# A change to a kernel

A Trainium2 kernel in raw Bass. Each change is traced through the code before it is run; then its result is given, and at the end why.

## The inputs

From the reference program:

~~~python
kernel_name = 'mk_conv_preact_d1_conv_nhwc384_839e98'
_drawn_inputs = setup_inputs
def setup_inputs(seed: int = 0):
    np.random.seed(seed)
    _w = jnp.asarray
    def _rec_inputs():
        import jax
        import jax.numpy as jnp
        _gk = jax.random.key(seed)
        x = -0.000357 + 1 * jax.random.normal(jax.random.fold_in(_gk, 1), (16, 56, 56, 384), jnp.float32)
        return x
    x = _rec_inputs()
    def _L0_conv_setup():
        import jax, jax.numpy as jnp
        import numpy as np
        WS = 7
        HEADS = 12
        HEAD_DIM = 32
        EMBED = 384
        SHIFTED = True
        DISP = WS // 2
        N = WS * WS
        NEG = float('-inf')
        def _shift_masks():
            ul = np.zeros((N, N), np.float32)
            ul[-DISP * WS:, :-DISP * WS] = NEG
            ul[:-DISP * WS, -DISP * WS:] = NEG
            lr = np.zeros((WS, WS, WS, WS), np.float32)
            lr[:, -DISP:, :, :-DISP] = NEG
            lr[:, :-DISP, :, -DISP:] = NEG
            lr = lr.reshape(N, N)
            return (ul, lr)
        def _rel_indices():
            idx = np.array([[x, y] for x in range(WS) for y in range(WS)])
            rel = idx[None, :, :] - idx[:, None, :] + WS - 1
            return rel
        key = jax.random.key(seed)
        k1, k2, k3, k4, k5 = jax.random.split(key, 5)
        B, H, W = (16, 56, 56)
        x = jax.random.normal(k1, (B, H, W, EMBED), jnp.float32)
        w_qkv = jax.random.normal(k2, (3 * HEADS * HEAD_DIM, EMBED), jnp.float32) * 0.02
        pos_emb = jax.random.normal(k3, (2 * WS - 1, 2 * WS - 1), jnp.float32)
        w_out = jax.random.normal(k4, (EMBED, HEADS * HEAD_DIM), jnp.float32) * 0.02
        b_out = jax.random.normal(k5, (EMBED,), jnp.float32) * 0.02
        return {'x': x, 'w_qkv': w_qkv, 'pos_emb': pos_emb, 'w_out': w_out, 'b_out': b_out}
    _L0_conv_all = _L0_conv_setup()
    _L0_conv_in = {k: v for k, v in _L0_conv_all.items() if k in ('w_qkv', 'pos_emb', 'w_out', 'b_out', )}
    del _L0_conv_all
    return {
        "x": x,
        "L0_conv_w_qkv": _L0_conv_in["w_qkv"],
        "L0_conv_pos_emb": _L0_conv_in["pos_emb"],
        "L0_conv_w_out": _L0_conv_in["w_out"],
        "L0_conv_b_out": _L0_conv_in["b_out"],
    }
def setup_inputs(seed=0):
    import zlib
    import numpy as np
    out = dict(_drawn_inputs(seed))
    spreads = {}
    factors = {'L0_conv_b_out': 2.851}
    for name, (base, spread) in spreads.items():
        noise = np.random.default_rng([zlib.crc32(name.encode()), seed]).standard_normal(out[name].shape)
        drawn = base * np.exp(spread * noise) if base else spread * noise
        out[name] = jnp.asarray(drawn.astype(out[name].dtype))
    for name, factor in factors.items():
        out[name] = (out[name] * factor).astype(out[name].dtype)
    return out
~~~

## The kernel

This version passes the check below. Parts that the changes do not touch are left out, as marked.

~~~python
from contextlib import ExitStack
from dataclasses import dataclass
import numpy as np
import concourse.bass as bass
from concourse import mybir
B, H, W, C = 16, 56, 56, 384
WS, HEADS, HD = 7, 12, 32
DISP = WS // 2
N = WS * WS
NW = W // WS
ROWS = B * (H // WS)
PAIRS = NW // 2
PT = 2 * N
RT = NW * N
HH = HEADS // 2
PAD = 64
KC = C // 128
GROUPS = 32
GC = C // GROUPS
EPS = 1e-5
TALL = WS - DISP
BIG = 1e30
SP_, SLABS, ST = 112, 4, 7
HALVES = 2 * SLABS
IMG_ROWS = H // WS
LAST = ROWS // 2 - 1
CONSTS = [("ident", 128), ("perm_in", 2 * PT), ("perm_out", 128), ("flip", 128), ("mask_rows", 512),
          ("picks", 128), ("patterns", 128), ("mask", 4 * N), ("eye", N), ("window", 2), ("own_head", HH),
          ("group", KC * GROUPS), ("mean_of", 128), ("ones", 128)]
CONST_AT, _at = {}, 0
for _name, _n in CONSTS:
    CONST_AT[_name] = (_at, _at + _n)
    _at += _n
CONST_COLS = _at
BIAS_ROWS, MASK_ROWS, MAX_ROWS = (0, 64), (49, 50, 51, 125, 126), (52, 113)
def place(kind, r, wc):
    if kind == 0:
        return r * 2 * WS + wc
    return wc * TALL + r if r < TALL else 2 * WS * TALL + wc * DISP + (r - TALL)
def constants():
    t = {n: np.zeros((128, k), np.float32) for n, k in CONSTS}
    t["ident"][:] = np.eye(128)
    pin = t["perm_in"].reshape(128, 2, PT)
    pout = t["perm_out"]
    for kind in range(2):
        for r in range(WS):
            for wc in range(2 * WS):
                w, c = divmod(wc, WS)
                pin[place(kind, r, wc), kind, w * N + r * WS + c] = 1
                pout[w * PAD + r * WS + c, place(0, r, wc)] = 1
    pads = [w * PAD + i for w in range(2) for i in range(N, PAD)]
    for n, p in enumerate(pads):
        pout[p, PT + n] = 1
    tok = np.arange(N)
    low, right = tok // WS >= TALL, tok % WS >= TALL
    for w in range(2):
        t["flip"][N - 1 - tok, w * PAD + tok] = 1
        t["eye"][w * PAD + tok, tok] = 1
        t["window"][w * PAD:(w + 1) * PAD, w] = 1
    for at in BIAS_ROWS:
        t["picks"][tok, at + N - 1 - tok] = 1
    for row, pattern in zip(MASK_ROWS, (np.ones(N), right, ~right, low, ~low)):
        t["patterns"][:N, row] = BIG * pattern
    t["own_head"][:] = 1
    for at in MAX_ROWS:
        for w in range(2):
            t["own_head"][at + w * HH:at + (w + 1) * HH] = np.eye(HH)
    rows = t["mask_rows"].reshape(128, 4, 2, PAD)
    mask = t["mask"].reshape(2, PAD, 4, N)
    m = MASK_ROWS
    for bottom in range(2):
        for edge in range(2):
            kind = 2 * bottom + edge
            rows[m[0], kind, :, N:] = -1
            for at in MAX_ROWS:
                for w in range(2):
                    rows[at + w * HH:at + (w + 1) * HH, kind, w, :] = -1
            if edge:
                rows[m[1], kind, 1, :N] = -1.0 * ~right
                rows[m[2], kind, 1, :N] = -1.0 * right
                mask[1, :N, kind] -= BIG * (right[:, None] != right[None, :])
            if bottom:
                rows[m[3], kind, :, :N] = -1.0 * ~low
                rows[m[4], kind, :, :N] = -1.0 * low
                mask[:, :N, kind] -= BIG * (low[:, None] != low[None, :])
    ch = np.arange(C).reshape(KC, 128).T
    t["group"][:] = (ch[:, :, None] // GC == np.arange(GROUPS)).reshape(128, -1)
    t["mean_of"][:] = 1.0 / (SP_ * HALVES)
    t["ones"][:] = 1.0
    return np.concatenate([t[n] for n, _ in CONSTS], axis=1)
def need(eng, sem, value):
    if isinstance(value, int) and value <= 0:
        return
    eng.wait_ge(sem, value)
FILL = [([("q", 0)], [("k", 0)], [("q", 1)]),
        ([("k", 1)], [("q", 2), ("x", 0)], [("k", 2), ("x", 1)]),
        ([("v", 0)], [("x", 2)], [("v", 1)]),
        ([("v", 2)], [], [("v", 3)])]
ROW_UNITS = [u for parts in FILL for part in parts for u in part]
STAT_KINDS = ("mean", "var")
FZ_MEAN, FZ_SPREAD, FZ = 6, 8, 21
MEAN_STEPS, ROOT_STEPS = FZ_SPREAD - 2, FZ - FZ_SPREAD - 1
BS_MADE, SC_MADE = 13, 17
LEAD = 4
BN_SPREAD, BN_EARLY = [7, 3, 1, 5, 7, 3, 1, 5], [11, 8, 5, 8, 0, 0, 0, 0]
PARTS = IMG_ROWS // 2
STAT_PART = PARTS - 2
@dataclass(frozen=True)
class Tick:
    image: object
    part: int
    @property
    def n(self):
        return self.image * PARTS + self.part
    @property
    def known(self):
        return isinstance(self.image, int)
    @property
    def first(self):
        return self.known and self.n == 0
    @property
    def last(self):
        return self.known and self.n == LAST
    @property
    def measures(self):
        return not (self.known and self.image == B - 1)
    @property
    def finishes(self):
        return self.part == STAT_PART and self.measures
    @property
    def back(self):
        return Tick(self.image, self.part - 1) if self.part else Tick(self.image - 1, PARTS - 1)
    @property
    def ahead_image(self):
        return self.image + (self.part + 1) // PARTS
CHUNKS, OVER, SHARE = RT // 128, RT % 128, 128 // (RT % 128)
IN_IMAGE = H // WS
XB, XB_AHEAD, BIAS_AHEAD = 8, 6, 2
STEPS = PAIRS * ROWS + 6
def chunk_at(t):
    row, p = divmod(t, PAIRS)
    row, part = {2: (row - 1, 0), 3: (row - 1, 1), 0: (row - 2, 2), 1: (row - 2, CHUNKS)}[p]
    if not 0 <= row < ROWS or part == CHUNKS and row % SHARE != SHARE - 1:
        return None
    return row, part
CHUNK_STEPS = [t for t in range(STEPS) if chunk_at(t)]
CHUNK_INDEX = {chunk_at(t): o for o, t in enumerate(CHUNK_STEPS)}
def chunks_before(t):
    return sum(u < t for u in CHUNK_STEPS)
def pieces(row, part):
    if part == CHUNKS:
        half = OVER * IN_IMAGE
        return [(half * i, half * i + half, row // IN_IMAGE + i + 1 - SHARE // IN_IMAGE, None) for i in range(SHARE // IN_IMAGE)]
    image, r = divmod(row, IN_IMAGE)
    out, top, a, b = [], (WS * r + DISP) * W, part * 128, part * 128 + 128
    cut = H * W - top
    if a < cut:
        out.append((0, min(b, cut) - a, image, top + a))
    if b > cut:
        out.append((max(a, cut) - a, 128, image, max(a, cut) - cut))
    return out
def moved(o):
    return 16 * sum(len(pieces(*chunk_at(CHUNK_STEPS[i]))) for i in range(o % XB, o + 1, XB))
def step_units(tk, k):
    first, second, third = ([u for u in part if u[0] != "x" or not tk.last] for part in FILL[k % 4])
    return first, second, [("mean", 0)] * (k == 4 and tk.finishes) + [("var", 0)] * (k == 5 and tk.finishes) + third
def units_in(tk, ks=range(8)):
    return [u for k in ks for part in step_units(tk, k) for u in part]
PRO_UNITS = 12 + 2 + 2 + 3 + 13
IMAGE_UNITS = sum(len(units_in(Tick(0, part))) for part in range(PARTS))
def units_before(tk):
    return PRO_UNITS + tk.image * IMAGE_UNITS + sum(len(units_in(Tick(tk.image, part))) for part in range(tk.part))
def unit_at(tk, k, kind, i):
    return len(units_in(tk, range(k))) + units_in(tk, [k]).index((kind, i))
def x_before(tk, k):
    return [(k - 1, u, c) for u, c in units_in(tk, [k - 1]) if u == "x"] if k else []
assert not any(u == "x" for u, _ in units_in(Tick(0, 0), [7]))
X_TICK = [next(k for k in range(4) if ("x", c) in units_in(Tick(0, 0), [k])) for c in range(KC)]
ROW_FIRST = PRO_UNITS - 13
def v_unit(tk, odd, p):
    if tk.first and odd == 0:
        return ROW_FIRST + ROW_UNITS.index(("v", p))
    k, by = (0 if odd else 4) + (2 if p < 2 else 3), tk if odd else tk.back
    return units_before(by) + unit_at(by, k, "v", p)
def build(nc, x, w_qkv, pos, w_out, b_out, const, y):
    fp32, f16, bf16, i32 = mybir.dt.float32, mybir.dt.float16, mybir.dt.bfloat16, mybir.dt.int32
    ALU, ACT, AX = mybir.AluOpType, mybir.ActivationFunctionType, mybir.AxisListType
    RMAX = bass.bass_isa.ReduceOp.max
    xt = x.rearrange("b h (e s) c -> b (h e) s c", s=SLABS * ST)
    ctx = ExitStack()
    with ctx:
        def sb(name, shape, dt):
            return ctx.enter_context(nc.sbuf_tensor(name, shape, dt))
        def sem(name):
            return ctx.enter_context(nc.semaphore(name))
        cst = sb("cst", [128, CONST_COLS], fp32)
        def const_of(name, rows=128):
            a, b = CONST_AT[name]
            return cst[0:rows, a:b]
        ident = const_of("ident")
        perm_in = const_of("perm_in", PT).rearrange("p (k n) -> p k n", k=2)
        perm_out = const_of("perm_out")
        mask_c = const_of("mask").rearrange("p (k n) -> p k n", k=4)
        group = const_of("group").rearrange("p (c g) -> p c g", c=KC)
        with nc.sbuf_tensor("wnat", [128, 9, C], fp32) as wnat:
            pass
        ath = sb("ath", [128, 2, KC, RT], f16)
        atl = sb("atl", [128, 2, KC, RT], f16)
        overh = sb("overh", [128, KC, 128], f16)
        overl = sb("overl", [128, KC, 128], f16)
        bout = sb("bout", [128, C], fp32)
        sb("unused", [128, 9 * C - 2 * KC * RT - KC * 128 - C], fp32)
        wonat = sb("wonat", [128, 3, C], fp32)
        wh = sb("wh", [128, KC, 3 * C], f16)
        wl = sb("wl", [128, KC, 3 * C], f16)
        woh = sb("woh", [128, KC, C], f16)
        wol = sb("wol", [128, KC, C], f16)
        brow = sb("brow", [1, C], fp32)
        amax = sb("amax", [128, 3], fp32)
        gmax = sb("gmax", [128, 3], fp32)
        p2 = sb("p2", [128, 3], fp32)
        sg = sb("sg", [128, 3], fp32)
        sc = sb("sc", [128, 8], fp32)
        bn = sb("bn", [128, N], fp32)
        bs = sb("bs", [128, N], fp32)
        bd = sb("bd", [128, N], fp32)
        bhi = sb("bhi", [128, N], f16)
        blo = sb("blo", [128, N], f16)
        bt = sb("bt", [128, 4, 128], f16)
        rb = sb("rb", [128, 2, HH, N], bf16)
        eb = sb("eb", [128, N], bf16)
        tq = sb("tq", [128, 2, N], bf16)
        bc = sb("bc", [128, 4, N], fp32)
        sx = sb("sx", [SP_, 2, ST, C], fp32)
        st6 = sb("st6", [SP_, SLABS, GROUPS, 6], fp32)
        red1 = sb("red1", [SP_, GROUPS], fp32)
        red2 = sb("red2", [SP_, GROUPS], fp32)
        red3 = sb("red3", [SP_, GROUPS], fp32)
        red4 = sb("red4", [SP_, GROUPS], fp32)
        dev = sb("dev", [SP_, SLABS, 2, GROUPS], fp32)
        dev2 = sb("dev2", [SP_, SLABS, 2, GROUPS], fp32)
        meanb = sb("meanb", [128, GROUPS], fp32)
        varb = sb("varb", [128, GROUPS], fp32)
        rs0 = sb("rs0", [128, GROUPS], fp32)
        rs1 = sb("rs1", [128, GROUPS], fp32)
        rs2 = sb("rs2", [128, GROUPS], fp32)
        spread = sb("spread", [128, KC, GROUPS], fp32)
        spread2 = sb("spread2", [128, KC, GROUPS], fp32)
        coef = sb("coef", [128, B + 2, 2 * KC], fp32)
        xs = sb("xs", [PT, 2, PAIRS, C], fp32)
        xb = sb("xb", [128, XB, C], fp32)
        xn = sb("xn", [128, KC, NW, N], fp32)
        xh = sb("xh", [128, 2, KC, NW, PAD], f16)
        xl = sb("xl", [128, 2, KC, NW, PAD], f16)
        qk = sb("qk", [128, 4, KC, RT], f16)
        stack = sb("stack", [96, 2, 4, 2, KC, RT], f16)
        vh = sb("vh", [128, 2, PAIRS, HEADS, HD + 1], f16)
        vl = sb("vl", [128, 2, PAIRS, HEADS, HD], f16)
        lg = sb("lg", [128, 2, HH, N], fp32)
        mx = sb("mx", [128, 2, HEADS], fp32)
        mw = sb("mw", [128, 2, 2, HH], fp32)
        mt = sb("mt", [128, 2, 128], bf16)
        pf = sb("pf", [128, HEADS, N], fp32)
        ph = sb("ph", [128, HEADS, 2 * PAD], f16)
        pl = sb("pl", [128, HEADS, 2 * PAD], f16)
        rv = sb("rv", [128, HEADS], fp32)
        av = sb("av", [128, HEADS, HD], fp32)
        ps_sa = ctx.enter_context(nc.psum_tensor("ps_sa", [128, 2, 512], fp32))
        ps_st = ctx.enter_context(nc.psum_tensor("ps_st", [128, 2, 512], fp32))
        ps_pv = ctx.enter_context(nc.psum_tensor("ps_pv", [128, 512], fp32))
        ps_post = ctx.enter_context(nc.psum_tensor("ps_post", [128, 512], fp32))
        ps_pj = [ctx.enter_context(nc.psum_tensor(f"ps_pj{i}", [128, 512], fp32)) for i in range(2)]
        rows_out = ps_sa[:, :, HH * N:(HH + 1) * N]
        pv_out = ps_pv[:, 0:HEADS * (HD + 1)].rearrange("p (h d) -> p h d", h=HEADS)
        at_out = ps_post[:, 0:KC * 128].rearrange("p (c n) -> p c n", c=KC)
        s_const = sem("const_loaded")
        s_init = sem("buffers_set")
        s_zero = sem("score_banks_zeroed")
        s_cast = sem("tables_cast")
        s_pre = sem("scalars_made")
        s_gmax = sem("maxima_spread")
        s_bias = sem("bias_tables_made")
        s_slab = [sem("slab_loaded_first"), sem("slab_loaded_second")]
        s_bn = sem("slab_measured")
        s_fz = sem("statistics_step")
        s_reached = sem("sp_waits_met")
        s_load = [sem("row_loaded_even"), sem("row_loaded_odd")]
        s_stack = [sem("stacks_filled_even"), sem("stacks_filled_odd")]
        s_dense = [sem(f"chunk_loaded_{i}") for i in range(XB)]
        s_store = [sem(f"chunk_stored_{i}") for i in range(XB)]
        s_pj = sem("unit_in_psum")
        s_pjr = sem("unit_taken")
        s_hi = sem("high_part_written")
        s_xh = sem("x_high_written")
        s_xl = sem("x_low_written")
        s_xb = sem("residual_made")
        s_sa = sem("scores_in_psum")
        s_lg = sem("logits_made")
        s_mx = sem("maxima_made")
        s_mh = sem("maxima_high")
        s_ml = sem("maxima_low")
        s_mw = sem("maxima_by_window")
        s_tp = sem("shift_rows_in_psum")
        s_tc = sem("shift_rows_taken")
        s_rb = sem("shift_rows_spread")
        s_st = sem("transposed_scores_in_psum")
        s_ph = sem("probabilities_high")
        s_pl = [sem("probabilities_low_first"), sem("probabilities_low_second")]
        s_pv = sem("attended_in_psum")
        s_rv = sem("sums_inverted")
        s_av = sem("attended_normalized")
        s_at = sem("attended_transposed")
# ... lines 313 to 317 left out
        K_LOW, K_HIGH, Q_HIGH, Q_LOW = range(4)
        STACK = 12 * 16
        LOADS = (2 * 3 + 4) * 16
        def unit_count(tk, k, kind, i):
            return units_before(tk) + unit_at(tk, k, kind, i) + 1
        def hi_index(tk, k, kind, i):
            before = 10 + 20 * tk.n + 10 * (k // 4)
            return before + [u for u in ROW_UNITS if u[0] != "x"].index((kind, i))
        def x_units(tk, k, c):
            return 6 + 6 * tk.n + 3 * (k // 4) + c
        def x_free(tk, odd):
            if tk.first and not odd:
                return ROW_FIRST + ROW_UNITS.index(("v", PAIRS - 1)) + 1
            return unit_count(tk if odd else tk.back, 3 if odd else 7, "v", PAIRS - 1)
        def load_pair(eng, tile_of, sems, pair, at):
            na, nb = TALL, DISP
# ... lines 334 to 336 left out
            pieces = []
            if pair < PAIRS - 1:
                c0 = 2 * WS * pair + DISP
                pieces.append((0, split, dram[bass.ds(row_a, na), c0:c0 + 2 * WS, :]))
# ... lines 341 to 350 left out
        def chunk_of(dram, image, token, n):
            if token is None:
                top = (WS * IN_IMAGE + DISP - 1) % H
                return dram[image, top:H:WS, W - OVER:W, :]
            return (x_flat if dram is x else y_flat)[image, token:token + n, :]
        def attended_parts(at, row, p):
            to = at[:, row % 2, :, :].rearrange("p c (r w) -> p c r w", w=W)
            from_ = at_out[:, :, 0:PT].rearrange("p c (r w) -> p c r w", w=2 * WS)
            first = 2 * WS * p + DISP
            n = min(2 * WS, W - first)
            parts = [(to[:, :, :, first:first + n], from_[:, :, :, 0:n])]
            if n < 2 * WS:
                parts.append((to[:, :, :, 0:2 * WS - n], from_[:, :, :, n:2 * WS]))
            return parts
        def over_columns(row):
            image, r = divmod(row, IN_IMAGE)
            at = OVER * (IN_IMAGE * (image % (SHARE // IN_IMAGE)) + (r + 1) % IN_IMAGE)
            return slice(at, at + OVER)
        def rows_of(tk, odd):
            first = 2 * WS * tk.part + WS * odd
            after = 2 * WS * ((tk.part + 1) % PARTS) if odd else first + WS
            return tk.image, first + DISP, after
        def ahead(tk):
            return Tick(tk.ahead_image, (tk.part + 1) % PARTS)
        def bias_kind(tk, odd, pair):
            edge = 1 if pair == PAIRS - 1 else 0
            return (2 if odd and tk.part == PARTS - 1 else 0) + edge
        block = ctx.enter_context(nc.Block())
        @block.sync
        def _(sp):
            sp.dma_start(cst[:, :], const[:, :]).then_inc(s_const, 16)
            sp.dma_start(wnat[:, :, :], w_qkv.rearrange("(a p) c -> p a c", p=128)).then_inc(s_const, 16)
            sp.dma_start(wonat[:, :, :], w_out.rearrange("(a p) c -> p a c", p=128)).then_inc(s_const, 16)
            sp.dma_start(brow[:, :], b_out.rearrange("(a c) -> a c", a=1)).then_inc(s_const, 16)
            def slab(img, s, b):
                sp.dma_start(sx[:, b, :, :], xt[img, :, s * ST:(s + 1) * ST, :]).then_inc(s_slab[b], 16)
            slab(0, 0, 0)
            slab(0, 1, 1)
            sp.wait_ge(s_init, 1)
            row = 2 * WS - 1
            for r in range(WS):
                windows = bass.AP(pos.tensor, r * row, [[1, WS], [row, WS], [1, WS]])
                for at in (0, 64):
                    q = at + r * WS
                    sp.dma_start(bn[q:q + WS, :].rearrange("p (r c) -> p r c", r=WS), windows).then_inc(s_const, 16)
            def load_row(tk, odd):
                at = rows_of(tk, odd)
                for p in range(PAIRS):
                    load_pair(sp, xs[:, odd, p, :], s_load[odd], p, at)
            load_row(Tick(0, 0), 0)
            load_row(Tick(0, 0), 1)
            for s in range(2, SLABS):
                sp.wait_ge(s_bn, s - 1)
                slab(0, s, s % 2)
            sp.wait_ge(s_bn, SLABS - 1)
            slab(1, 0, 0)
            sp.wait_ge(s_bn, SLABS)
            slab(1, 1, 1)
            def reach(sem, value):
                if not (isinstance(value, int) and value <= 0):
                    sp.wait_ge(sem, value)
                    sp.sem_inc(s_reached, 1)
            def stack_row(b, done_units, free):
                reach(s_pjr, done_units)
                reach(s_st, free)
                for part, (kp, qp) in enumerate(((K_HIGH, Q_HIGH), (K_HIGH, Q_LOW), (K_LOW, Q_HIGH))):
                    to = slice(32 * part, 32 * part + 32)
                    for g in range(4):
                        sp.dma_start(stack[to, b, g, :, :, :],
                                     qk[32 * g:32 * g + 32, kp:qp + 1:qp - kp, :, :]).then_inc(s_stack[b], 16)
            stack_row(0, ROW_FIRST + ROW_UNITS.index(("k", KC - 1)) + 1, 0)
            def reload(tk, j):
                odd, p = j // 4, j % 4
                if tk.last:
                    return
                if p == 0:
                    reach(s_pj, ROW_FIRST + 13 if tk.first and odd else
                          (ROW_FIRST if tk.first else unit_count(tk.back, 4 * odd + X_TICK[2], "x", 2)))
                load_pair(sp, xs[:, odd, p, :], s_load[odd], p, rows_of(ahead(tk), odd))
            for j in range(LEAD):
                reload(Tick(0, 0), j)
            def step(tk):
                n = tk.n
                for k in range(8):
                    odd, p, t = k // 4, k % 4, 8 * n + k
                    if k == 5 and tk.measures:
                        reach(s_bn, SLABS + 1 + n)
                        slab_at = ((tk.part + 2) % PARTS) * ST
                        img = (tk.image + (tk.part + 2) // PARTS + 1) & (B - 1)
                        sp.dma_start(sx[:, n % 2, :, :], xt[img, :, slab_at:slab_at + ST, :]).then_inc(s_slab[n % 2], 16)
                    store(t)
                    load_chunk(t + XB_AHEAD)
                    if p == 1 and not (tk.last and odd):
                        stack_row(1 - odd, unit_count(tk, 4 * odd + 1, "k", 2), 8 * n + 4 * odd)
                    if not (tk.last and k + LEAD >= 8):
                        reload(tk if k + LEAD < 8 else ahead(tk), (k + LEAD) % 8)
            def load_chunk(t):
                if not chunk_at(t):
                    return
                o = chunks_before(t)
                if o >= XB:
                    reach(s_store[o % XB], moved(o - XB))
                for a, b, image, token in pieces(*chunk_at(t)):
                    sp.dma_start(xb[a:b, o % XB, :], chunk_of(x, image, token, b - a)).then_inc(s_dense[o % XB], 16)
            def store(t):
                if not chunk_at(t):
                    return
                o = chunks_before(t)
                reach(s_fin, o + 1)
                for a, b, image, token in pieces(*chunk_at(t)):
                    sp.dma_start(chunk_of(y, image, token, b - a), xb[a:b, o % XB, :]).then_inc(s_store[o % XB], 16)
            def image(m):
                for part in range(PARTS):
                    step(Tick(m, part))
            for m in range(B):
                image(m)
            for t in range(8 * (LAST + 1), STEPS):
                store(t)
                load_chunk(t + XB_AHEAD)
            for o in range(len(CHUNK_STEPS) - XB, len(CHUNK_STEPS)):
                sp.wait_ge(s_store[o % XB], moved(o))
        @block.gpsimd
        def _(pool):
            nc.gpsimd.memset(bn[:, :], 0.0).then_inc(s_init, 1)
            nc.gpsimd.memset(xh[:, :, :, :, :], 0.0).then_inc(s_init, 1)
            nc.gpsimd.memset(xl[:, :, :, :, :], 0.0).then_inc(s_init, 1)
            nc.gpsimd.memset(vh[:, :, :, :, :], 1.0).then_inc(s_init, 1)
            nc.gpsimd.memset(ph[:, :, :], 0.0).then_inc(s_init, 1)
            nc.gpsimd.memset(pl[:, :, :], 0.0).then_inc(s_init, 1)
            pool.wait_ge(s_init, 5)
            for w in range(2):
                nc.gpsimd.memset(ph[:, :, w * PAD + N:(w + 1) * PAD], 1.0).then_inc(s_init, 1)
            pool.wait_ge(s_pre, 3)
            nc.gpsimd.partition_all_reduce(gmax[:, :], amax[:, :], 128, RMAX).then_inc(s_gmax, 1)
            def x_low(unit, index, slot, b, c, used):
                pool.wait_ge(s_pjr, unit)
                pool.wait_ge(s_xh, index + 1)
                need(pool, s_pj, used)
                nc.gpsimd.tensor_tensor(xl[:, b, c, :, 0:N], xn[:, slot, :, :], xh[:, b, c, :, 0:N],
                                        ALU.subtract).then_inc(s_xl, 1)
            def residual(t):
                if not chunk_at(t):
                    return
                o = chunks_before(t)
                pool.wait_ge(s_dense[o % XB], moved(o))
                nc.gpsimd.tensor_tensor(xb[:, o % XB, :], xb[:, o % XB, :], bout[:, :], ALU.add).then_inc(s_xb, 1)
            for c in range(KC):
                x_low(ROW_FIRST - KC + c + 1, c, c, 0, c, 0)
            for c in range(KC):
                x_low(ROW_FIRST + ROW_UNITS.index(("x", c)) + 1, KC + c, c, 1, c, 0)
            pool.wait_ge(s_pjr, 14)
            def split_probabilities(t, spread):
                pool.wait_ge(s_rb, spread)
                pool.wait_ge(s_ph, t + 1)
                need(pool, s_pv, t)
                nc.gpsimd.tensor_tensor(pl[PAD:, :, PAD:PAD + N], pf[PAD:, :, :], ph[PAD:, :, PAD:PAD + N],
                                        ALU.subtract).then_inc(s_pl[1], 1)
            def x_lows(tk, k):
                for at, kind, c in x_before(tk, k):
                    odd = at // 4
                    x_low(unit_count(tk, at, kind, c), x_units(tk, at, c), c, odd, c, x_free(tk, odd))
            def step(tk):
                n = tk.n
                for k in range(8):
                    t = 8 * n + k
                    pool.wait_ge(s_tc, t + 1)
                    need(pool, s_st, t)
                    nc.gpsimd.tensor_tensor(
                        rb[:, :, :, :], tq[:, :, :].unsqueeze(2).broadcast_to([128, 2, HH, N]),
                        const_of("own_head").unsqueeze(1).unsqueeze(3).broadcast_to([128, 2, HH, N]),
                        ALU.mult).then_inc(s_rb, 1)
                    if not (tk.first and k < 1):
                        split_probabilities(t - 1, t + 1)
                        pool.wait_ge(s_pl[1], t)
                    if not (tk.last and k >= 4):
                        x_lows(tk, k)
                    residual(t + BIAS_AHEAD)
            def image(m):
                for part in range(PARTS):
                    step(Tick(m, part))
            for m in range(B):
                image(m)
            split_probabilities(8 * (LAST + 1) - 1, 8 * (LAST + 1))
            pool.wait_ge(s_pl[1], 8 * (LAST + 1))
            for t in range(8 * (LAST + 1), STEPS):
                residual(t + BIAS_AHEAD)
        @block.scalar
        def _(act):
            def high(unit, kind, i, b, p_free, stack_sem, stack_need, bank):
                act.wait_ge(s_pj, unit)
                if kind == "v":
                    need(act, s_pv, p_free)
                    nc.scalar.activation(vh[:, b, i, :, 0:HD], ps_pj[bank][:, 0:C].rearrange("p (h d) -> p h d", h=HEADS),
                                         ACT.Copy).then_inc(s_hi, 1)
                else:
                    need(act, stack_sem, stack_need)
                    nc.scalar.activation(qk[:, K_HIGH if kind == "k" else Q_HIGH, i, :], ps_pj[bank][:, 0:RT],
                                         ACT.Copy).then_inc(s_hi, 1)
            def x_high(unit, slot, b, c, used):
                act.wait_ge(s_pjr, unit)
                need(act, s_pj, used)
                nc.scalar.activation(xh[:, b, c, :, 0:N], xn[:, slot, :, :], ACT.Copy).then_inc(s_xh, 1)
            act.wait_ge(s_init, 8)
            for c in range(KC):
                x_high(ROW_FIRST - KC + c + 1, c, 0, c, 0)
            u = ROW_FIRST
            for kind, i in ROW_UNITS:
                if kind == "x":
                    x_high(u + 1, i, 1, i, 0)
                else:
                    high(u + 1, kind, i, 0, 0, None, 0, u % 2)
                u += 1
            def units(tk, k, part):
                base, n = units_before(tk), tk.n
                odd = k // 4
                for kind, i in step_units(tk, k)[part]:
                    j = unit_at(tk, k, kind, i)
                    if kind not in STAT_KINDS and kind != "x":
                        high(base + j + 1, kind, i, 1 - odd, 8 * n + 4 * odd - 4 + i + 1,
                             s_stack[odd], STACK * (n + 1), j % 2)
            def x_highs(tk, k):
                for at, kind, c in x_before(tk, k):
                    odd = at // 4
                    x_high(unit_count(tk, at, kind, c), c, odd, c, x_free(tk, odd))
            def step(tk):
                for k in range(8):
                    t = 8 * tk.n + k
                    if not (tk.first and k < 1):
                        probabilities(t - 1)
                    if k % 4 == 3 and t > 3:
                        keep_over(t - 4)
                    if not (tk.first and k < 3):
                        attended_high(t - 3)
                    if not (tk.last and k >= 4):
                        units(tk, k, 0)
                    shift_rows(t)
                    if not (tk.first and k < 1):
                        probabilities_high(t - 1)
                    if not (tk.last and k >= 4):
                        x_highs(tk, k)
                        units(tk, k, 1)
                        units(tk, k, 2)
            def attended_high(t):
                row, p = divmod(t, PAIRS)
                act.wait_ge(s_at, t + 1)
                if row >= 2:
                    act.wait_ge(s_out, CHUNK_INDEX[row - 2, CHUNKS - 1] + 1)
                for to, from_ in attended_parts(ath, row, p):
                    ins = nc.scalar.activation(to, from_, ACT.Copy)
                ins.then_inc(s_ah, 1)
            def keep_over(t):
                row = t // PAIRS
                act.wait_ge(s_al, t + 1)
                if row >= SHARE:
                    act.wait_ge(s_out, CHUNK_INDEX[row // SHARE * SHARE - 1, CHUNKS] + 1)
                for over, of in ((overh, ath), (overl, atl)):
                    ins = nc.scalar.activation(over[:, :, over_columns(row)], of[:, row % 2, :, RT - OVER:RT], ACT.Copy)
                ins.then_inc(s_over, 1)
            def shift_rows(t):
                act.wait_ge(s_tp, t + 1)
                need(act, s_rb, t)
                nc.scalar.activation(tq[:, :, :], rows_out, ACT.Copy).then_inc(s_tc, 1)
            def probabilities(t):
                act.wait_ge(s_st, t + 1)
                for w in range(2):
                    need(act, s_pl[w], t)
                nc.scalar.activation(pf[:, :, :].rearrange("p (a h) n -> p a (h n)", a=2), ps_st[:, :, 0:HH * N], ACT.Exp,
                                     scale=sc[:, 0:1])
            def probabilities_high(t):
                need(act, s_pv, t)
                for w in range(2):
                    rows = slice(w * PAD, (w + 1) * PAD)
                    e = nc.scalar.activation(
                        ph[rows, :, w * PAD:w * PAD + N].rearrange("p (a h) n -> p a h n", a=2),
                        ps_st[rows, :, 0:HH * N].rearrange("p a (h n) -> p a h n", h=HH), ACT.Exp, scale=sc[rows, 0:1])
                e.then_inc(s_ph, 1)
            act.wait_ge(s_pre, SC_MADE)
            def image(m):
                for part in range(PARTS):
                    step(Tick(m, part))
            for m in range(B):
                image(m)
            end = 8 * (LAST + 1)
            probabilities(end - 1)
            attended_high(end - 3)
            probabilities_high(end - 1)
            attended_high(end - 2)
            attended_high(end - 1)
            keep_over(end - 1)
        @block.vector
        def _(dve):
            made = [0]
            def pre(ins):
                made[0] += 1
                ins.then_inc(s_pre, 1)
                dve.wait_ge(s_pre, made[0])
            def measure(slab_slot, groups, done, b=0):
                for g in groups:
                    last = nc.vector.bn_stats(st6[:, slab_slot, g, :], sx[:, b, :, g * GC:(g + 1) * GC])
                if done:
                    last.then_inc(s_bn, 1)
            nc.vector.memset(ps_sa[:, :, :], 0.0).then_inc(s_zero, 1)
            dve.wait_ge(s_slab[0], 16)
            measure(0, range(GROUPS), True)
            dve.wait_ge(s_const, 16 * (4 + 2 * WS))
            nc.vector.tensor_reduce(amax[:, 0:1], wnat[:, :, :], AX.XY, ALU.max, apply_absolute_value=True).then_inc(s_pre, 1)
            nc.vector.tensor_reduce(amax[:, 1:2], wonat[:, :, :], AX.XY, ALU.max, apply_absolute_value=True).then_inc(s_pre, 1)
            nc.vector.tensor_reduce(amax[:, 2:3], bn[:, :], AX.X, ALU.max, apply_absolute_value=True).then_inc(s_pre, 1)
            made[0] = 3
            dve.wait_ge(s_gmax, 1)
            pre(nc.vector.tensor_scalar(gmax[:, 0:2], gmax[:, 0:2], 2.0 ** -20, None, ALU.max))
            pre(nc.vector.tensor_scalar(p2[:, 0:2].bitcast(i32), gmax[:, 0:2].bitcast(i32), 0x7F800000, None, ALU.bitwise_and))
            pre(nc.vector.reciprocal(sg[:, 0:2], p2[:, 0:2]))
            pre(nc.vector.scalar_tensor_tensor(sc[:, 0:1], p2[:, 0:1], HD ** -0.5, p2[:, 0:1], ALU.mult, ALU.mult))
            pre(nc.vector.scalar_tensor_tensor(sc[:, 1:2], sg[:, 0:1], HD ** 0.5, sg[:, 0:1], ALU.mult, ALU.mult))
            pre(nc.vector.tensor_tensor(sc[:, 2:3], p2[:, 0:1], p2[:, 1:2], ALU.mult))
            pre(nc.vector.tensor_scalar(gmax[:, 2:3], gmax[:, 2:3], sc[:, 1:2], 2.0 ** -60, ALU.mult, ALU.max))
            pre(nc.vector.tensor_scalar(p2[:, 2:3].bitcast(i32), gmax[:, 2:3].bitcast(i32), 0x7F800000, None, ALU.bitwise_and))
            pre(nc.vector.reciprocal(sg[:, 2:3], p2[:, 2:3]))
            pre(nc.vector.tensor_scalar(bs[:, :], bn[:, :], sc[:, 1:2], None, ALU.mult))
            assert made[0] == BS_MADE
            pre(nc.vector.tensor_scalar(bd[:, :], bs[:, :], sg[:, 2:3], None, ALU.mult))
            pre(nc.vector.tensor_copy(bhi[:, :], bd[:, :]))
            pre(nc.vector.tensor_tensor(blo[:, :], bd[:, :], bhi[:, :], ALU.subtract))
            pre(nc.vector.tensor_copy(bt[:, :, :].rearrange("p a b -> p (a b)"), const_of("mask_rows")))
            for w in range(2):
                cols = slice(w * PAD, w * PAD + N)
                for part, at in ((bhi, 0), (blo, 64)):
                    nc.vector.tensor_copy(bt[at:at + N, :, cols],
                                          part[at:at + N, :].unsqueeze(1).broadcast_to([N, 4, N])).then_inc(s_bias, 1)
            for hh in range(2):
                nc.vector.scalar_tensor_tensor(mt[:, hh, :], const_of("picks"), p2[:, 2:3], const_of("patterns"),
                                               ALU.mult, ALU.add).then_inc(s_bias, 1)
            nc.vector.tensor_copy(eb[:, :], const_of("eye")).then_inc(s_bias, 1)
            dve.wait_ge(s_bias, 7)
            assert made[0] == SC_MADE
            u = 0
            for kind in ("w", "o"):
                for c in range(KC):
                    for a in range(3 if kind == "w" else 1):
                        hi_, lo_ = (wh, wl) if kind == "w" else (woh, wol)
                        s = sg[:, 0:1] if kind == "w" else sg[:, 1:2]
                        cols = slice(a * C, (a + 1) * C)
                        dve.wait_ge(s_pj, u + 1)
                        nc.vector.tensor_scalar(hi_[:, c, cols], ps_pj[u % 2][:, 0:C], s, None, ALU.mult).then_inc(s_cast, 1)
                        dve.wait_ge(s_cast, u + 1)
                        nc.vector.scalar_tensor_tensor(lo_[:, c, cols], ps_pj[u % 2][:, 0:C], s, hi_[:, c, cols],
                                                       ALU.mult, ALU.subtract).then_inc(s_pjr, 1)
                        u += 1
            dve.wait_ge(s_pj, u + 1)
            nc.vector.tensor_tensor(bc[:, :, :], mask_c, ps_pj[u % 2][:, 0:N].unsqueeze(1).broadcast_to([128, 4, N]),
                                    ALU.add).then_inc(s_pjr, 1)
            u += 1
# ... lines 704 to 706 left out
            def stat_sums():
                nc.vector.tensor_reduce(red1[:, :], st6[:, :, :, 1:5:3].rearrange("p s g e -> p g s e"), AX.XY,
                                        ALU.add).then_inc(s_fz, 1)
                nc.vector.tensor_reduce(red2[:, :], st6[:, :, :, 2:6:3].rearrange("p s g e -> p g s e"), AX.XY,
                                        ALU.add).then_inc(s_fz, 1)
            def stat_mean(unit, bank):
                dve.wait_ge(s_pj, unit)
                nc.vector.tensor_copy(meanb[:, :], ps_pj[bank][:, 0:GROUPS]).then_inc(s_pjr, 1)
# ... lines 715 to 734 left out
            def stat_var(unit, bank):
                dve.wait_ge(s_pj, unit)
                nc.vector.tensor_scalar(varb[:, :], ps_pj[bank][:, 0:GROUPS], EPS, None, ALU.add).then_inc(s_pjr, 1)
                dve.wait_ge(s_pjr, unit)
                nc.vector.tensor_scalar(rs1[:, :].bitcast(i32), varb[:, :].bitcast(i32), 1, None,
                                        ALU.logical_shift_right).then_inc(s_fz, 1)
# ... lines 741 to 774 left out
            def x_norm(unit, bank, index, slot, img, c):
                dve.wait_ge(s_pj, unit)
                need(dve, s_xh, index - KC + 1)
                need(dve, s_xl, index - KC + 1)
                nc.vector.tensor_scalar(xn[:, slot, :, :].rearrange("p w n -> p (w n)"), ps_pj[bank][:, 0:RT],
                                        coef[:, img, c:c + 1], coef[:, img, KC + c:KC + c + 1],
                                        ALU.subtract, ALU.mult).then_inc(s_pjr, 1)
# ... lines 782 to 819 left out
            def logits(t, tk, k):
                dve.wait_ge(s_sa, t + 1)
                bias = bc[:, bias_kind(tk, k // 4, k % 4), :]
                nc.vector.tensor_tensor(lg[:, :, :, :], ps_sa[:, :, 0:HH * N].rearrange("p a (h n) -> p a h n", h=HH),
                                        bias.unsqueeze(1).unsqueeze(1).broadcast_to([128, 2, HH, N]),
                                        ALU.add).then_inc(s_lg, 1)
            def attended_low(t):
                row, p = divmod(t, PAIRS)
                dve.wait_ge(s_ah, t + 1)
                if row >= 2:
                    dve.wait_ge(s_out, CHUNK_INDEX[row - 2, CHUNKS - 1] + 1)
                    dve.wait_ge(s_over, row - 1)
                for (to, from_), (high, _) in zip(attended_parts(atl, row, p), attended_parts(ath, row, p)):
                    ins = nc.vector.tensor_tensor(to, from_, high, ALU.subtract)
                ins.then_inc(s_al, 1)
            def maxima(t, k):
                dve.wait_ge(s_lg, t + 1)
                nc.vector.tensor_reduce(mx[:, k % 2, :], lg[:, :, :, :].rearrange("p a h n -> p (a h) n"), AX.X,
                                        ALU.max).then_inc(s_mx, 1)
            def maxima_by_window(t, k):
                dve.wait_ge(s_mx, t + 1)
                nc.vector.tensor_tensor(
                    mw[:, :, :, :], mx[:, k % 2, :].rearrange("p (a h) -> p a h", a=2).unsqueeze(2).broadcast_to([128, 2, 2, HH]),
                    const_of("window").unsqueeze(1).unsqueeze(3).broadcast_to([128, 2, 2, HH]), ALU.mult).then_inc(s_mw, 1)
            def max_columns(part):
                at = MAX_ROWS[part]
                return mt[:, :, at:at + 2 * HH].rearrange("p a (w h) -> p a w h", w=2)
            def maxima_high(t):
                dve.wait_ge(s_mw, t + 1)
                need(dve, s_tp, t)
                nc.vector.tensor_copy(max_columns(0), mw[:, :, :, :]).then_inc(s_mh, 1)
            def maxima_low(t):
                dve.wait_ge(s_mh, t + 1)
                nc.vector.tensor_tensor(max_columns(1), mw[:, :, :, :], max_columns(0), ALU.subtract).then_inc(s_ml, 1)
            def invert(t):
                dve.wait_ge(s_pv, t + 1)
                nc.vector.reciprocal(rv[:, :], pv_out[:, :, HD]).then_inc(s_rv, 1)
            def normalize(t):
                dve.wait_ge(s_rv, t + 1)
                need(dve, s_at, t)
                nc.vector.tensor_tensor(av[:, :, :], pv_out[:, :, 0:HD], rv[:, :].unsqueeze(2).broadcast_to([128, HEADS, HD]),
                                        ALU.mult).then_inc(s_av, 1)
            def output(t):
                if not chunk_at(t):
                    return
                o = chunks_before(t)
                dve.wait_ge(s_out, o + 1)
                dve.wait_ge(s_xb, o + 1)
                nc.vector.scalar_tensor_tensor(xb[:, o % XB, :], ps_post[:, 0:C], sc[:, 2:3], xb[:, o % XB, :],
                                               ALU.mult, ALU.add).then_inc(s_fin, 1)
            def split_probabilities(t):
                dve.wait_ge(s_ph, t + 1)
                need(dve, s_pv, t)
                nc.vector.tensor_tensor(pl[0:PAD, :, 0:N], pf[0:PAD, :, :], ph[0:PAD, :, 0:N],
                                        ALU.subtract).then_inc(s_pl[0], 1)
            def step(tk):
                measured, n = 0, tk.n
                groups_at = BN_EARLY if tk.finishes else BN_SPREAD
                steps = iter([(stat_after_mean, i) for i in range(MEAN_STEPS)] + [(stat_root, i) for i in range(ROOT_STEPS)])
                def between(since=4):
                    if not tk.finishes or k < since:
                        return
                    f, i = next(steps, (None, 0))
                    if f:
                        if f is stat_after_mean and i == 0:
                            dve.wait_ge(s_pjr, unit_count(tk, 4, "mean", 0))
                        f(tk.image + 1, FZ * (tk.image + 1), i)
                for k in range(8):
                    t = 8 * n + k
                    logits(t, tk, k)
                    maxima(t, k)
                    if tk.finishes and k == 4:
                        dve.wait_ge(s_bn, SLABS + 2 + n)
                        stat_sums()
                    maxima_by_window(t, k)
                    between(5)
                    maxima_high(t)
                    between(5)
                    maxima_low(t)
                    if not (tk.first and k < 3):
                        attended_low(t - 3)
                    if not (tk.last and k >= 4):
                        units(tk, k, 0)
                    if not (tk.first and k < 2):
                        invert(t - 2)
                    if not (tk.first and k < 2):
                        normalize(t - 2)
                    if not (tk.last and k >= 4):
                        units(tk, k, 1)
                    if tk.measures and k == 0:
                        dve.wait_ge(s_slab[(n + 1) % 2], 16 * (3 + (n + 1) // 2))
                    if tk.measures and groups_at[k]:
                        measure((tk.part + 1) % PARTS, range(measured, measured + groups_at[k]),
                                measured + groups_at[k] == GROUPS, (n + 1) % 2)
                        measured += groups_at[k]
                    between(5)
                    output(t)
                    between(5)
                    if not (tk.first and k < 1):
                        split_probabilities(t - 1)
                    if not (tk.last and k >= 4):
                        units(tk, k, 2)
                    between()
                    between()
            def image(m):
                for part in range(PARTS):
                    step(Tick(m, part))
            for m in range(B):
                image(m)
            end = 8 * (LAST + 1)
            attended_low(end - 3)
            invert(end - 2)
# ... lines 932 to 938 left out
            attended_low(end - 1)
            for t in range(end + 2, STEPS):
                output(t)
        @block.tensor
        def _(pe):
            mm = nc.tensor.matmul
            def bank_free(unit):
                need(pe, s_pjr, unit - 2)
# ... lines 947 to 964 left out
            def stat_unit(kind, unit, bank, fz):
                bank_free(unit)
                pe.wait_ge(s_fz, fz)
                mm(ps_pj[bank][:, 0:GROUPS], const_of("mean_of", SP_), (red1 if kind == "mean" else red4)[:, :],
                   start=True, stop=True).then_inc(s_pj, 1)
# ... lines 970 to 972 left out
            def x_unit(unit, bank, b, c, loaded):
                bank_free(unit)
                pe.wait_ge(s_load[b], loaded)
                for p in range(PAIRS):
                    m = nc.tensor.transpose(ps_pj[bank][:, p * PT:(p + 1) * PT], xs[:, b, p, c * 128:(c + 1) * 128],
                                            perm_in[:, 1 if p == PAIRS - 1 else 0, :])
                m.then_inc(s_pj, 1)
            def project_unit(unit, bank, kind, i, b, x_ready):
# ... lines 981 to 1003 left out
            def units(tk, k, part):
                base, odd, n = units_before(tk), k // 4, tk.n
                for kind, i in step_units(tk, k)[part]:
                    j = unit_at(tk, k, kind, i)
                    if kind == "x":
                        x_unit(base + j + 1, j % 2, odd, i, LOADS * (n + 2))
                    elif kind in STAT_KINDS:
                        stat_unit(kind, base + j + 1, j % 2, FZ * (tk.image + 1) + (2 if kind == "mean" else FZ_MEAN))
                    else:
                        project_unit(base + j + 1, j % 2, kind, i, 1 - odd, 6 * n + 6 + 3 * odd)
            def score_blocks(out, b, p, hh, transposed, **flags):
                for hi in range(HH):
                    c, g = divmod(hh * HH + hi, 4)
                    for w in range(2):
                        cols = slice((2 * p + w) * N, (2 * p + w + 1) * N)
                        k_, q_ = stack[0:96, b, g, 0, c, cols], stack[0:96, b, g, 1, c, cols]
                        a, r = (k_, q_) if transposed else (q_, k_)
                        m = mm(out[w * PAD:w * PAD + N, hh, hi * N:(hi + 1) * N], a, r, **flags)
                return m
            def scores(t, tk, k):
                odd, p, n = k // 4, k % 4, tk.n
                if p == 0:
                    pe.wait_ge(s_stack[odd], STACK * (n + 1))
                need(pe, s_lg, t)
                need(pe, s_tc, t)
                for hh in range(2):
                    m = score_blocks(ps_sa, odd, p, hh, False, start=True, stop=True)
                m.then_inc(s_sa, 1)
            def shift_rows(t):
                pe.wait_ge(s_ml, t + 1)
                need(pe, s_tc, t)
                for hh in range(2):
                    m = mm(rows_out[:, hh, :], mt[:, hh, :], eb[:, :], start=True, stop=True)
                m.then_inc(s_tp, 1)
# ... lines 1038 to 1062 left out
            def transpose_attended(t):
                pe.wait_ge(s_av, t + 1)
                need(pe, s_fin, chunks_before(t + 3))
                for c in range(KC):
                    m = nc.tensor.transpose(at_out[:, c, :],
                                            av[:, 4 * c:4 * c + 4, :].rearrange("p h d -> p (h d)"), perm_out)
                m.then_inc(s_at, 1)
            def project_out(t):
                if not chunk_at(t):
                    return
                row, part = chunk_at(t)
                pe.wait_ge(s_al, min(t - 2, PAIRS * ROWS))
                need(pe, s_fin, chunks_before(t))
                if part == CHUNKS:
                    pe.wait_ge(s_over, row + 1)
                for c in range(KC):
                    if part == CHUNKS:
                        high, low = overh[:, c, :], overl[:, c, :]
                    else:
# ... lines 1082 to 1085 left out
            def back(tk, k, lag):
                return (tk, k - lag) if k >= lag else (tk.back, k - lag + 8)
            def step(tk):
                for k in range(8):
                    t = 8 * tk.n + k
                    if not (tk.first and k < 1):
                        transposed_scores(t - 1, *back(tk, k, 1))
                    scores(t, tk, k)
                    if not (tk.first and k < 3):
                        transpose_attended(t - 3)
                    if not (tk.last and k >= 4):
                        units(tk, k, 0)
                    if not (tk.first and k < 2):
                        attend(t - 2, *back(tk, k, 2))
                    shift_rows(t)
                    if not (tk.last and k >= 4):
                        units(tk, k, 1)
                    project_out(t)
                    if not (tk.last and k >= 4):
                        units(tk, k, 2)
            def image(m):
                for part in range(PARTS):
                    step(Tick(m, part))
# ... lines 1109 to 1111 left out
            for m in range(B):
                image(m)
            end = 8 * (LAST + 1)
            transposed_scores(end - 1, Tick(B - 1, PARTS - 1), 7)
            transpose_attended(end - 3)
# ... lines 1117 to 1121 left out
            transpose_attended(end - 1)
            for t in range(end + 2, STEPS):
                project_out(t)
def kernel(x, L0_conv_w_qkv, L0_conv_pos_emb, L0_conv_w_out, L0_conv_b_out):
    import concourse.bacc as bacc
    from concourse.bass_utils import run_bass_kernel_spmd
    arrays = {"x": x, "w_qkv": L0_conv_w_qkv, "pos": L0_conv_pos_emb, "w_out": L0_conv_w_out,
              "b_out": L0_conv_b_out, "tables": constants()}
    arrays = {f"in_{k}": np.ascontiguousarray(v) for k, v in arrays.items()}
    nc = bacc.Bacc("TRN2", target_bir_lowering=False, num_devices=1)
    args = [nc.dram_tensor(k, a.shape, mybir.dt.from_np(a.dtype), kind="ExternalInput").ap() for k, a in arrays.items()]
    out = nc.dram_tensor("out", (B, H, W, C), mybir.dt.float32, kind="ExternalOutput").ap()
    build(nc, *args, out)
    r = run_bass_kernel_spmd(nc, [arrays], core_ids=[0])
    return r.results[0]["out"]
~~~

## The check

Each version is built for the chip and then run in the instruction-level simulator with its race detector on. The run must end, and the outputs must be finite and agree with the reference within bounds. A version can fail by a data race, a semaphore race, a deadlock, NaN or inf, wrong values, a read of memory that it has not written, or a refusal by the build. The simulator fills memory that was never written with NaN and refuses most reads of bytes that still belong to an earlier tile.

## Change 1, to the kernel above

~~~diff
--- before.py
+++ after.py
@@ -136,10 +136,10 @@
 CHUNKS, OVER, SHARE = RT // 128, RT % 128, 128 // (RT % 128)
 IN_IMAGE = H // WS
 XB, XB_AHEAD, BIAS_AHEAD = 8, 6, 2
-STEPS = PAIRS * ROWS + 6
+STEPS = PAIRS * ROWS + 7
 def chunk_at(t):
     row, p = divmod(t, PAIRS)
-    row, part = {2: (row - 1, 0), 3: (row - 1, 1), 0: (row - 2, 2), 1: (row - 2, CHUNKS)}[p]
+    row, part = {3: (row - 1, 0), 0: (row - 2, 1), 1: (row - 2, 2), 2: (row - 2, CHUNKS)}[p]
     if not 0 <= row < ROWS or part == CHUNKS and row % SHARE != SHARE - 1:
         return None
     return row, part
@@ -530,6 +530,7 @@
                     step(Tick(m, part))
             for m in range(B):
                 image(m)
+            pool.wait_ge(s_xb, chunks_before(8 * (LAST + 1) + BIAS_AHEAD))
             split_probabilities(8 * (LAST + 1) - 1, 8 * (LAST + 1))
             pool.wait_ge(s_pl[1], 8 * (LAST + 1))
             for t in range(8 * (LAST + 1), STEPS):
~~~

### Trace

1. Hunks in order.
 - `STEPS` goes from 4·128+6 = 518 to 519. It bounds `CHUNK_STEPS` and the tail loops of SP, Pool, DVE and PE.
 - `chunk_at` moves every output chunk one step later: (row,0) to 4row+7, (row,1) to 4row+8, (row,2) to 4row+9, the shared leftover chunk to 4row+10. This touches `xb`, `ps_post`, `ath/atl`, `overh/overl`, and s_dense, s_xb, s_out, s_fin, s_store.
 - Pool gains `pool.wait_ge(s_xb, chunks_before(8 * (LAST + 1) + BIAS_AHEAD))` before its tail.

2. Enumeration. ROWS = 128, CHUNKS = 3, SHARE = 16, so 384+8 = 392 chunks. The first is at t=7. The last is (127, CHUNKS): row value 129, p=2, t=518, the last trip below 519. Order within and across rows is unchanged, so `CHUNK_INDEX`, slots o%8 and `moved(o)` keep their values.

3. Is chunk 0's data ready? `project_out(7)` waits `s_al` ≥ min(5, 512), which covers `attended_low(0..4)`, all of row 0. In a middle trip, (20,0) at t=87 waits 85, and row 20 ends at attended index 83. Each `attended_low` first waits `s_ah`, so both halves are there.

4. Can row+2 overwrite `ath` too soon? Row 22 begins with `attended_high(88)` at ACT step 91, and waits `s_out` for (20,2), which PE now issues at step 89. Both `attended_high` and `attended_low` carry that wait. It points to an earlier step, so the later chunk cannot cause a cycle.

5. Leftover buffers. `keep_over` of row 15 runs at ACT step 67; PE reads at step 70 after `s_over` ≥ 16. `keep_over` of row 16 runs at ACT step 71 and waits `s_out` for (15, CHUNKS), issued by PE at 70. The margin is one step, yet PE's step 70 needs nothing from ACT after `keep_over` at 71. That order holds.

6. `ps_post` carries both the transposes and the projection. `transpose_attended(t-3)` at step t waits `chunks_before(t)` outputs; `project_out(t)` waits the same count plus `s_al` ≥ t-2, meaning ACT and DVE have read the transpose. In a step with no chunk, now usually p=2, what guards the next transpose? It waits `s_av` for t-2, from a DVE `normalize` issued after `attended_low(t-3)`; the Trainium skill's PSUM page calls VectorE's queue strict FIFO. The next-step transpose is held by that `s_av` wait.

7. Could SP block itself? At p=1 `store(t)` now usually waits `s_fin` before `stack_row`. DVE's `output(t)` needs PE's `project_out(t)` in the same step, while the new stack is used at the next p=0, three steps on. At k=5 of a finishing tick, PE issues `project_out(5)` before the var unit, and DVE runs `output(5)` before `units(tk, k, 2)`; both engines keep the same order. No loop arises.

8. `xb` reuse. At SP step t the load is for t+6; chunk o-8 has step at most t-2, so its store has been issued, and `reach(s_store...)` waits for its full count. Chunk 0 loads at SP step 1. Chunk 518 loads in the tail at t=512. `residual(t+2)` waits `s_dense`, `output` waits `s_xb`, and the store waits `s_fin`.

9. New Pool wait. Steps 0..511 issue residuals for 2..513. Chunks at 514 or later are the four of row 127 (515 to 518), so the value is 388, exactly what Pool has issued. Those loads come from SP steps up to 507 and need no tail work from Pool. The wait is met. Tail residuals cover 514..520; 519 and 520 give None.

10. Tail of PE and DVE. Step 513 formerly had no chunk and now has (126,2). The calls for 512 and 513 fall in lines partly left out; the printed loops resume at `end + 2`, consistent with both steps being handled before. Printed tails then cover 514..518 on both engines. With 513 handled, `project_out(513)` needs `s_al` ≥ 511, that is `attended_low(510)`, and `transpose_attended(end-1)` waits for chunk 513's output. The left-out lines cannot be checked further.

11. Weighing: no fault appears in the printed lines. The riskiest new access is the leftover read at step 70 against its rewrite at 71, closed by `act.wait_ge(s_out, CHUNK_INDEX[row // SHARE * SHARE - 1, CHUNKS] + 1)`. The residual doubt is the left-out tail. The forecast is that the version passes.

Verdict before the run: it passes the check (chance of passing: 87 in 100).

### Result

The version passed the check. It also gave the right result on a Trainium2 chip.

## Why change 1 passed

A near version failed with a data race:

~~~text
RaceCondition: Serialization hazard (Pool instruction with Q7 core 4 reading SBUF partitions 64-79 then Pool instruction with Q7 core 0 reading SBUF partitions 64-79): the earlier instruction is Pool instruction #1810 and engine Pool is only synchronized with Pool instructions through #1809 when the current instruction issues; two Q7 cores both reading, or both writing, the same 16 SBUF partitions at the same time can corrupt data and hang the Pool engine (seen on trn2 hardware). Make the Pool engine wait for the earlier instruction's completion before it issues the current one.
Earlier instruction:
[cut]
~~~

From that version to this one:

~~~diff
--- before.py
+++ after.py
@@ -531,4 +531,5 @@
             for m in range(B):
                 image(m)
+            pool.wait_ge(s_xb, chunks_before(8 * (LAST + 1) + BIAS_AHEAD))
             split_probabilities(8 * (LAST + 1) - 1, 8 * (LAST + 1))
             pool.wait_ge(s_pl[1], 8 * (LAST + 1))
~~~

The tightest place is Pool's exit from the main loop. In the old schedule `residual(513)` made no instruction, since it was chunk (126, CHUNKS) and 126 % 16 is 14. In the new one it is (126, 2), a real add over partitions 0-127, issued last in step 511.

The next Pool instruction is `split_probabilities(511, 512)`, on `pl[PAD:, ...]`, which starts at partition 64. Cores are counted from the operand's start, so core 0 takes 64-79 there and core 4 takes them in the residual. The message names exactly these cores, and the one line that the repair adds waits on `s_xb`, which only residuals raise, so its pair is these two instructions.

Within the loop, `rb` runs after each residual, and the split waits `pool.wait_ge(s_rb, spread)`. That `rb` completes only after every core has finished the residual before it. At the exit no new `rb` comes: `s_rb` ≥ 512 was met before `residual(513)`, and `s_ph` and `s_pv` do not count residuals.

The added wait is for `chunks_before(514)` = 392 − 4 = 388, the completion of `residual(513)`. The rule comes from the message; the Trainium skill's GPSIMD page likewise says that consecutive Pool instructions are no barrier between cores.

The trace in hindsight. The forecast was right, but the deciding risk was not named. Step 9 counted the wait correctly (388, with chunks 515 to 518 left) and showed that it can be met, without asking what it orders. Step 10 also noted that 513 "formerly had no chunk", yet did not join this to Pool.

Step 11 is false in "the riskiest new access is the leftover read at step 70": the near version shows it to be `residual(513)` followed by `split_probabilities(511, 512)`.

The recounted numbers in steps 2 to 9 hold. Step 10 rested partly on left-out tail lines; the passing run settles that doubt for the simulator, and the right result on the chip agrees.

To carry over. When a schedule shift gives a once-empty Pool call a real instruction, check its next Pool neighbour at loop exits: if the operands start at different partitions, a wait must cover the earlier one's completion.
